# A change to a kernel

A Trainium2 kernel in raw Bass. Each change is traced through the code before it is run; then its result is given, and at the end why.

## The inputs

The reference program's inputs, by name, type and shape:

~~~text
L0_attn_x: float32 [8, 1024, 128]
L0_attn_w_wave: float32 [128, 24]
L0_attn_b_wave: float32 [24]
L0_attn_w_query: float32 [128, 128]
L0_attn_b_query: float32 [128]
L0_attn_key_weight: float32 [16]
L0_attn_w_se1: float32 [128, 32]
L0_attn_b_se1: float32 [32]
L0_attn_w_se2: float32 [32, 128]
L0_attn_b_se2: float32 [128]
L0_attn_w_out: float32 [128, 128]
L0_ffn_shared_w1: float32 [512, 128]
L0_ffn_shared_w2: float32 [128, 512]
L0_ffn_experts_w1: float32 [8, 512, 128]
L0_ffn_experts_w2: float32 [8, 128, 512]
L0_ffn_gate_w: float32 [8, 128]
~~~

## The kernel

This version passes the check below. Parts that the changes do not touch are left out, as marked.

~~~python
from contextlib import ExitStack
import concourse.bass as bass
from concourse import mybir
def build_program(nc, x, w_wave, b_wave, w_query, b_query, key_weight, w_se1, b_se1, w_se2, b_se2,
                  w_out, shared_w1, shared_w2, experts_w1, experts_w2, gate_w, out):
    F32, F32R, BF16 = mybir.dt.float32, mybir.dt.float32r, mybir.dt.bfloat16
    U32 = mybir.dt.uint32
    ALU = mybir.AluOpType
    ACT = mybir.ActivationFunctionType
    AX = mybir.AxisListType.X
    P = 128
    B, L, C = x.shape
    NT = L // P
    NH = w_wave.shape[1] // 3
    D = C // NH
    NW, NQ = w_wave.shape[1], w_query.shape[1]
    NP = NW + NQ
    MAXK = 16
    NK = MAXK + 1
    NE = experts_w1.shape[0]
    HID = experts_w1.shape[1]
    NHC = HID // P
    HALF = L // 2
    EPS = 1e-5
    LOW, HIGH = 264, 336
    MAGIC = float(3 * 2 ** 22)
    NU = 2 * (NE + 1)
    HB = P // 2
    NJ = L // HB
    def window(j):
        first, end = j * HB - LOW, j * HB + HIGH
        if first < 0:
            return 0, 0, 0, -(-end // P)
        if end > L:
            c = first // P
            return 0, c, c * P, NT - c
        copy = 1 if first % P == SHIFTS[1] else 2
        return copy, first // P, first, -(-(end - first) // P)
    SHIFTS = (0, (-LOW) % P, (HB - LOW) % P)
    SLOTS = [(j, i) for j in range(NJ) for i in range(window(j)[3])]
    SLOTS_BEFORE = [sum(window(k)[3] for k in range(j)) for j in range(NJ + 1)]
    NS = len(SLOTS)
    WMAX = P * max(window(j)[3] for j in range(NJ))
    MISS = -256.0
    UNITS_AFTER = (2, 2, 2, 2, 2, 2, 2, 1)
    NX, NWT = 2, 3
    ctx = ExitStack()
    with ctx:
        def sb(name, shape, dt=F32):
            return ctx.enter_context(nc.sbuf_tensor(name, shape, dt))
        def sem(name):
            return ctx.enter_context(nc.semaphore(name))
        ident = sb("ident", [P, P])
# ... lines 54 to 72 left out
        w1_hi = sb("w1_hi", [P, NE + 1, HID], F32R)
        w1_lo = sb("w1_lo", [P, NE + 1, HID], F32R)
        w2T = sb("w2T", [P, NE + 1, NHC, C])
# ... lines 76 to 108 left out
        denom = sb("denom", [P, NT * NH])
        rdenom = sb("rdenom", [P, NT * NH])
        samp = sb("samp", [P, 2, WMAX])
        place = sb("place", [P, 2, WMAX])
        above = sb("above", [HB, WMAX])
        dist = sb("dist", [P, 2, WMAX], F32R)
        miss = sb("miss", [HB + 2, 2, WMAX], F32R)
# ... lines 116 to 122 left out
        hidden = sb("hidden", [P, 2, NHC, HALF])
# ... lines 124 to 128 left out
        gap = sb("gap", [P, NT])
        gate12 = sb("gate12", [P, 2, NT])
        picked = logits
        shared = sb("shared", [P, 2 * (NE + 1) * HID])
        raw_w1 = shared[:, 0:(NE + 1) * HID].rearrange("p (e k d) -> p e k d", e=NE + 1, d=C)
        raw_w2 = shared[:, (NE + 1) * HID:].rearrange("p (e h) -> p e h", e=NE + 1)
        moved = shared[:, 0:2 * (NT - 1) * C].rearrange("p (a t c) -> p a t c", a=2, c=C)
        proj = shared[:, 5 * L:5 * L + NT * NP].rearrange("p (t n) -> p t n", t=NT)
        se_tanh, se_lin = shared[0:C // 4, 0:L], shared[0:C // 4, L:2 * L]
# ... lines 138 to 142 left out
        bank = [ctx.enter_context(nc.psum_tensor(f"bank{i}", [P, 512], F32)) for i in range(8)]
        turn = bank[0:NX]
        ahead_ps = bank[2]
        mixed = bank[3:5]
        misc = bank[4]
        up = bank[5:7]
        down = bank[7]
        NG = 5 * NT
        NR = 2 * NT + NT * NH
        MAX_AT = 2 * NG + 2 * NR
        names = ("setup_consts setup_act setup_dve raw_loaded small_loaded gate_turned "
                 "weights_turned weights_hi weights_free "
                 "x_loaded res_loaded var2_ready rstd2_ready var_ready rstd_ready xn_ready x_ready rows_moved xn_turned xnT_ready "
                 "proj_done proj_ready tanh_ready silu_ready wave_ready geometry geometry_twice "
# ... lines 157 to 162 left out
                 "logits_done logits_read gap_ready gap_tanh up_done silu_done down_done acc_done stored "
                 "dve_seq pool_seq").split()
        s = {n: sem(n) for n in names}
        max_rows = (s["max_rows_even"], s["max_rows_odd"])
        x_dram = x.rearrange("b (t p) c -> p (b t) c", p=P)
        out_dram = out.rearrange("b (t p) c -> p (b t) c", p=P)
        class Chain:
            def __init__(self, eng, sem):
                self.eng, self.sem, self.n = eng, sem, 0
            def __call__(self, ins):
                self.n += 1
                ins.then_inc(self.sem, 1)
            def wait(self):
                self.eng.wait_ge(self.sem, self.n)
        def clear_semaphores():
            with nc.Block(no_gpsimd_drain=True) as block:
                @block.sync
                def _(sp):
                    for n in names[0::5]:
                        sp.sem_clear(s[n])
                @block.gpsimd
                def _(pool):
                    for n in names[1::5]:
                        pool.sem_clear(s[n])
                @block.scalar
                def _(act):
                    for n in names[2::5]:
                        act.sem_clear(s[n])
                @block.vector
                def _(dve):
                    for n in names[3::5]:
                        dve.sem_clear(s[n])
                @block.tensor
                def _(pe):
                    for n in names[4::5]:
                        pe.sem_clear(s[n])
        def setup():
            with nc.Block() as block:
                @block.sync
                def _(sp):
                    sp.dma_start(x_in[:], x_dram[:, 0:NT, :]).then_inc(s["x_loaded"], 16)
                    for e in range(NE):
                        sp.dma_start(raw_w1[:, e], experts_w1[e].rearrange("(k p) d -> p k d", p=P)
                                     ).then_inc(s["raw_loaded"], 16)
                    sp.dma_start(raw_w1[:, NE], shared_w1.rearrange("(k p) d -> p k d", p=P)
                                 ).then_inc(s["raw_loaded"], 16)
                    sp.dma_start(raw_w2[:, 0:NE], experts_w2.rearrange("e d h -> d e h")
                                 ).then_inc(s["raw_loaded"], 16)
                    sp.dma_start(raw_w2[:, NE], shared_w2).then_inc(s["raw_loaded"], 16)
                    sp.wait_ge(s["x_loaded"], 16)
                @block.gpsimd
                def _(pool):
                    seq = Chain(pool, s["pool_seq"])
                    nc.gpsimd.memset(ident[:], 0.0)
                    seq(nc.gpsimd.memset(ident_bf[:], 0.0))
                    seq.wait()
                    for m in (ident, ident_bf):
                        nc.gpsimd.affine_select(out=m[:], in_=m[:], compare_op=ALU.not_equal, fill=1.0,
                                                base=0, pattern=[[-1, P]], channel_multiplier=1)
                    nc.gpsimd.memset(minus_half[:], -0.5)
                    iota = dict(allow_small_or_imprecise_dtypes=True)
                    nc.gpsimd.iota(rows[:], [[1, L]], base=0, channel_multiplier=0, **iota)
                    nc.gpsimd.iota(centers, [[P, NT]], base=0, channel_multiplier=1, **iota)
                    nc.gpsimd.iota(strides[:, 0:NK], [[1, NK]], base=0, channel_multiplier=0, **iota)
                    nc.gpsimd.iota(strides[:, NK:], [[-1, MAXK]], base=-1, channel_multiplier=0, **iota)
                    nc.gpsimd.iota(falling[:], [[-1, NK]], base=MAXK, channel_multiplier=0, **iota)
                    nc.gpsimd.iota(expert_ids[:], [[1, NE]], base=0, channel_multiplier=0,
                                   **iota).then_inc(s["setup_consts"], 1)
                @block.scalar
                def _(act):
                    small = [(w_proj[:, 0:NW], w_wave), (w_proj[:, NW:NP], w_query),
                             (bias_proj[:, 0:NW], b_wave.partition_broadcast(P)),
                             (bias_proj[:, NW:NP], b_query.partition_broadcast(P)),
                             (key_w[:, 0, :], key_weight.partition_broadcast(P)),
                             (se1_w[:], w_se1), (se2_w[:], w_se2),
                             (se1_b[:, 0:1], b_se1.rearrange("(p a) -> p a", a=1)),
                             (se2_b[:, 0:1], b_se2.rearrange("(p a) -> p a", a=1)),
                             (out_w[:], w_out), (gate_raw[:], gate_w)]
                    for dst, src in small:
                        act.dma_start(dst, src).then_inc(s["small_loaded"], 16)
                    for g in range(2 * (NE + 1)):
                        act.wait_ge(s["weights_turned"], g + 1)
                        e = g % (NE + 1)
                        dst = w1_hi[:, e, :] if g <= NE else w2T[:, e].rearrange("p k d -> p (k d)")
                        nc.scalar.activation(dst, turn[g % 2][:], ACT.Copy).then_inc(s["weights_hi"], 1)
                    act.wait_ge(s["gate_turned"], 1)
                    nc.scalar.activation(gate_wT[:], misc[:, 0:NE], ACT.Copy)
                @block.tensor
                def _(pe):
                    pe.wait_ge(s["setup_consts"], 1)
                    pe.wait_ge(s["raw_loaded"], 16 * (NE + 3))
                    for g in range(2 * (NE + 1)):
                        e = g % (NE + 1)
                        if g >= 2:
                            pe.wait_ge(s["weights_hi"], g - 1)
                            pe.wait_ge(s["weights_free"], min(g - 1, NE + 1))
                        for k in range(NHC):
                            src = raw_w1[:, e, k, :] if g <= NE else raw_w2[:, e, k * P:(k + 1) * P]
                            ins = nc.tensor.transpose(turn[g % 2][:, k * P:(k + 1) * P], src, ident[:])
                        ins.then_inc(s["weights_turned"], 1)
                    pe.wait_ge(s["small_loaded"], 16 * 11)
                    nc.tensor.transpose(misc[:, 0:NE], gate_raw[:], ident[0:NE, 0:NE]
                                        ).then_inc(s["gate_turned"], 1)
                @block.vector
                def _(dve):
                    for g in range(NE + 1):
                        dve.wait_ge(s["weights_hi"], g + 1)
                        nc.vector.tensor_tensor(w1_lo[:, g, :], turn[g % 2][:],
                                                w1_hi[:, g, :].bitcast(F32), ALU.subtract
                                                ).then_inc(s["weights_free"], 1)
                    dve.wait_ge(s["setup_consts"], 1)
                    for hf in range(2):
                        for i in range(2):
                            nc.vector.tensor_copy(pick[:, hf, i * HB:(i + 1) * HB], ident[:, hf * HB:(hf + 1) * HB])
                    nc.vector.tensor_tensor(half_ident[:], ident[:, 0:HB], ident[:, HB:P], ALU.add)
                    nc.vector.tensor_reduce(stats[:, 0, 0:2, 0:4], ident[:].rearrange(
                        "p (g q d) -> p q g d", q=2, d=D), AX, ALU.add).then_inc(s["dve_seq"], 1)
                    dve.wait_ge(s["dve_seq"], 1)
                    nc.vector.tensor_reduce(parity[:], stats[:, 0, 0:2, 0:4], AX, ALU.add)
                    for r in range(2):
                        for h in range(NH):
                            for i in range(2):
                                nc.vector.tensor_scalar(miss_diag[0:HB, r, h, i * HB:(i + 1) * HB],
                                                        ident[0:HB, 0:HB], MISS, None, ALU.mult)
                    for k in range(2):
                        nc.vector.tensor_scalar(miss[HB:HB + 2, k, :], rows[HB:HB + 2, 0:WMAX], 0.0, 1.0,
                                                ALU.mult, ALU.add)
                    dve.wait_ge(s["small_loaded"], 16 * 11)
                    for h in range(1, NH):
                        nc.vector.tensor_copy(key_w[:, h, :], key_w[:, 0, :])
                    nc.vector.tensor_scalar(se1_b[:, 1:2], se1_b[:, 0:1], 0.5, None, ALU.mult)
                    nc.vector.tensor_scalar(se2_b[:, 1:2], se2_b[:, 0:1], 0.5, None, ALU.mult)
                    nc.vector.tensor_scalar(out_w[:], out_w[:], 0.5, None, ALU.mult)
        def step(b, attention, ffn, ahead):
# ... lines 297 to 299 left out
            def ffn_units(n):
                for _ in range(n):
                    plan.extend(units.pop(0) if units else [])
            def begin(n):
                plan.extend([("exponent", n), ("exp", n)])
# ... lines 305 to 308 left out
            behind[2] += [("ffn head", 2), ("ffn head", 3)]
            for j, k in ((4, 0), (5, 1), (6, 2), (7, 3), (8, 4), (9, 5), (10, 6), (11, 7)):
                behind[j] += [("sums", k)]
            if ahead:
                behind[4] += [("ahead root", 0)]
                for j, k in ((3, 0), (5, 1), (6, 2), (7, 3), (8, 4), (9, 5), (10, 6), (12, 7), (13, 8), (14, 9)):
                    behind[j] += [("ahead", k)]
            plan.append(("ffn norm", 0))
            if attention:
# ... lines 318 to 342 left out
                            begin(n)
                            begun = n + 1
                    plan += unit[NHC:]
                for k in range(4):
                    plan.append(("post", k))
                    if k < 3:
                        ffn_units(1)
                    if k < 2 and ahead:
                        plan.append(("ahead", 10 + k))
# ... lines 352 to 361 left out
            def expert_of(m):
                return m // (NE + 1), (m - 1) % (NE + 1) if m % (NE + 1) else NE
            with nc.Block(no_gpsimd_drain=True) as block:
                @block.sync
                def _(sp):
                    def load_max_rows(t, done):
                        for part in range(2):
                            sp.dma_start(miss_diag[HB + part:HB + part + 1, t % 2].bitcast(F32),
                                         max_parts[t * NH:(t + 1) * NH, part, :].bitcast(F32)).then_inc(done, 16)
                    def store(hf):
                        sp.dma_start(out_dram[:, bass.ds((b - 1) * NT + hf * NT // 2, NT // 2), :],
                                     acc[:, hf * NT // 2:(hf + 1) * NT // 2]).then_inc(s["stored"], 16)
                    if attention:
                        sp.dma_start(x_res[:], x_dram[:, bass.ds(b * NT, NT), :]).then_inc(s["res_loaded"], 16)
                        for a in range(2):
                            r = SHIFTS[a + 1]
                            sp.dma_start(moved[0:P - r, a], xn[r:P, 0:NT - 1]).then_inc(s["rows_moved"], 16)
                            sp.dma_start(moved[P - r:P, a], xn[0:r, 1:NT]).then_inc(s["rows_moved"], 16)
                        if ahead:
                            sp.dma_start(x_in[:], x_dram[:, bass.ds((b + 1) % B * NT, NT), :]
                                         ).then_inc(s["x_loaded"], 16)
                        for t in range(2, NT):
                            sp.wait_ge(s["exponents"], SLOTS_BEFORE[2 * t - 2])
                            load_max_rows(t, max_rows[t % 2])
                    if ffn:
                        sp.wait_ge(s["acc_done"], NE + 1)
                        store(0)
                    if ahead:
                        sp.wait_ge(s["max_ready"], 1)
                        for t in range(2):
                            load_max_rows(t, s["first_rows"])
                    if ffn:
                        sp.wait_ge(s["acc_done"], 2 * (NE + 1))
                        store(1)
                        sp.wait_ge(s["stored"], 32)
                    if attention:
                        sp.wait_ge(max_rows[0], 16 * (NT - 2))
                        sp.wait_ge(max_rows[1], 16 * (NT - 2))
                        sp.wait_ge(s["rows_moved"], 64)
                        sp.wait_ge(s["res_loaded"], 16)
                    if ahead:
                        sp.wait_ge(s["first_rows"], 64)
                        if attention:
                            sp.wait_ge(s["x_loaded"], 16)
                @block.gpsimd
                def _(pool):
                    seq = Chain(pool, s["pool_seq"])
                    def reciprocal_root(a):
                        pool.wait_ge(s[("var_ready", "var2_ready")[a]], 1)
                        nc.gpsimd.tensor_tensor(rstd[:, a], var_eps[:, a], minus_half[:, a], ALU.pow
                                                ).then_inc(s[("rstd_ready", "rstd2_ready")[a]], 1)
                    def base(j, first=False):
                        _, _, lo, chunks = window(j)
                        w = chunks * P
                        k = j % 2
                        of = twice[:, k].rearrange("p (i t) -> p i t", t=NT)[:, :, j // 2:j // 2 + 1]
                        if first:
                            pool.wait_ge(s["geometry_out"], 1)
                            if attention:
                                pool.wait_ge(s["window_ready"], NJ - 2)
                        elif j >= 4:
                            pool.wait_ge(s["window_ready"], j - 3)
                        r = samp[:, k, 0:w]
                        seq(nc.gpsimd.tensor_scalar(r, rows[:, lo:lo + w], of[:, 3], of[:, 4], ALU.mult, ALU.add))
                        seq.wait()
                        seq(nc.gpsimd.tensor_scalar(r, r, MAGIC, MAGIC - MAXK, ALU.add, ALU.max))
                        seq.wait()
                        seq(nc.gpsimd.tensor_scalar(r, r, MAGIC + MAXK, MAGIC, ALU.min, ALU.subtract))
                        seq.wait()
                        nc.gpsimd.tensor_scalar(place[:, k, 0:w], r, of[:, 0], of[:, 2], ALU.mult, ALU.add
                                                ).then_inc(s["first_candidates" if first else "candidates"], 1)
                    def terms(part):
                        a = part % 2
                        v = sums[:, a].rearrange("p (t h) k -> p t h k", t=NT)
                        if part < 2:
                            seq(nc.gpsimd.tensor_tensor(
                                v, (slope_s[:], slope_e)[a].unsqueeze(3).broadcast_to([P, NT, NH, NK]),
                                kept[:].unsqueeze(2).broadcast_to([P, NT, NH, NK]), ALU.mult))
                        elif part < 4:
                            seq.wait()
                            nc.gpsimd.tensor_tensor(
                                v, v, neg_max[:].unsqueeze(3).broadcast_to([P, NT, NH, NK]), ALU.add
                                ).then_inc(s["sums_ready"], 1)
                        else:
                            pool.wait_ge(s["sums_exp"], 1)
                            nc.gpsimd.tensor_tensor(
                                v, v, some[:].unsqueeze(2).broadcast_to([P, NT, NH, NK]), ALU.mult
                                ).then_inc(s["sums_masked"], 1)
                    for what, n in plan:
                        if what == "ffn norm" and n == 0:
                            reciprocal_root(1)
                        elif what == "ahead root":
                            reciprocal_root(0)
                        elif what == "ahead" and n == 11:
                            base(0, first=True)
                            base(1, first=True)
                        elif what == "base":
                            base(n)
                        elif what == "sums" and n != 4 and n != 7:
                            terms(n if n < 4 else n - 1)
                @block.scalar
                def _(act):
                    def copy(dst, src):
                        return nc.scalar.activation(dst, src, ACT.Copy)
                    def ffn_head():
                        for i in range(2):
                            act.wait_ge(s["xn2_turned"], i + 1)
                            copy(xT_hi[:, i * HALF:(i + 1) * HALF], up[i][:]).then_inc(s["hi_ready"], 1)
                            copy(xn2T[:, i * HALF:(i + 1) * HALF], up[i][:]).then_inc(s["xn2T_ready"], 1)
                    def gap_tanh():
                        act.wait_ge(s["gap_ready"], 1)
                        nc.scalar.activation(gap[:], gap[:], ACT.Tanh, scale=0.5).then_inc(s["gap_tanh"], 1)
                    def prepare(part):
                        if part in (2, 3):
                            i = part - 2
                            act.wait_ge(s["xn_turned"], i + 1)
                            copy(next_xT[:, i * HALF:(i + 1) * HALF], ahead_ps[:]).then_inc(s["xnT_ready"], 1)
                        elif part == 7:
                            act.wait_ge(s["proj_ready"], 3)
                            if attention:
                                act.wait_ge(s["wide_ready"], 1)
                            nc.scalar.activation(half_tanh, proj, ACT.Tanh, scale=0.5
                                                 ).then_inc(s["tanh_ready"], 1)
                        elif part == 11:
                            if attention:
                                act.wait_ge(s["mixed_slot"], NS)
                            act.wait_ge(s["x_ready"], 1)
                            copy(xn[:], x_in[:])
                        elif part == 8:
                            act.wait_ge(s["silu_ready"], 1)
                            wv = proj[:, :, 0:NW].rearrange("p t (k h) -> p t k h", k=3)
                            nc.scalar.activation(wave[:, :, 0:3:2, :], wv[:, :, 0:3:2, :], ACT.Tanh, scale=0.5)
                            nc.scalar.activation(wave[:, :, 1, :], wv[:, :, 1, :], ACT.Tanh
                                                 ).then_inc(s["wave_ready"], 1)
                    def exps(n):
                        act.wait_ge(s["exponents"], n + 1)
                        if n >= NWT:
                            act.wait_ge(s["mixed_slot"], n - NWT + 1)
                        nc.scalar.activation(weightT[:, n % NWT], turn[n % NX][:], ACT.Exp
                                             ).then_inc(s["weights_ready"], 1)
                    def sums_exp():
                        act.wait_ge(s["sums_ready"], 2)
                        flat = sums[:].rearrange("p a n k -> p (a n k)")
                        nc.scalar.activation(flat, flat, ACT.Exp).then_inc(s["sums_exp"], 1)
                    def unit(n):
                        m, k = n // NHC, n % NHC
                        if m >= 2 and k == 0:
                            act.wait_ge(s["down_done"], m - 1)
                        act.wait_ge(s["up_done"], n + 1)
                        nc.scalar.activation(hidden[:, m % 2, k, :], up[n % 2][:], ACT.Silu
                                             ).then_inc(s["silu_done"], 1)
                    def post(part):
                        for i in range(2):
                            half = slice(i * HALF, (i + 1) * HALF)
                            if part == 1:
                                act.wait_ge(s["se1_done"], i + 1)
                                nc.scalar.activation(se_tanh[:, half], mixed[i][0:C // 4, :], ACT.Tanh,
                                                     scale=0.5, bias=se1_b[:, 1:2]).then_inc(s["se1_tanh"], 1)
                            elif part == 2:
                                act.wait_ge(s["se2_done"], i + 1)
                                nc.scalar.activation(se_gate[:, half], turn[i][:], ACT.Tanh,
                                                     scale=0.5, bias=se2_b[:, 1:2]).then_inc(s["se2_tanh"], 1)
                            elif part == 3:
                                act.wait_ge(s["out_done"], i + 1)
                                nc.scalar.activation(out_tanh[:, half], turn[i][:], ACT.Tanh,
                                                     scale=0.5).then_inc(s["out_tanh_ready"], 1)
                    for what, n in plan:
                        if what == "ffn head" and n == 0:
                            ffn_head()
                        elif what == "ffn head" and n == 2:
                            gap_tanh()
# ... lines 533 to 543 left out
                def _(pe):
                    def turn_all(src, banks, signal):
                        for i, ps in enumerate(banks):
                            turn_four(lambda t: src(4 * i + t), ps, signal)
                    def turn_four(src, ps, signal):
                        for t in range(4):
                            ins = nc.tensor.transpose(ps[:, t * P:(t + 1) * P], src(t), ident[:])
                        ins.then_inc(s[signal], 1)
                    def ffn_turn():
                        pe.wait_ge(s["xn2_ready"], 1)
                        turn_all(lambda t: xn2[:, t, :], up, "xn2_turned")
                    def ffn_logits():
                        pe.wait_ge(s["xn2T_ready"], 2)
                        for t in range(NT):
                            ins = nc.tensor.matmul(down[:, t * NE:(t + 1) * NE], xn2T[:, t * P:(t + 1) * P],
                                                   gate_wT[:], start=True, stop=True)
                        ins.then_inc(s["logits_done"], 1)
# ... lines 561 to 581 left out
                    def geometry_twice():
                        pe.wait_ge(s["geometry"], 1)
                        pe.wait_ge(s["proj_ready"], 3)
                        for hf in range(2):
                            ins = nc.tensor.matmul(ahead_ps[:, hf * NG:(hf + 1) * NG], pick[:, hf, :], token[:, 0:NG],
                                                   start=True, stop=True)
                        ins.then_inc(s["geometry_twice"], 1)
                    def params_twice():
                        pe.wait_ge(s["params"], 1)
                        pe.wait_ge(s["geometry_out"], 1)
                        for hf in range(2):
                            nc.tensor.matmul(ahead_ps[:, 2 * NG + hf * NR:2 * NG + (hf + 1) * NR], pick[:, hf, :],
                                             token[:, NG:NG + NR], start=True, stop=True)
                        nc.tensor.transpose(ahead_ps[0:NT * NH, MAX_AT:MAX_AT + P],
                                            neg_max[:].rearrange("p t h -> p (t h)"), ident[:]
                                            ).then_inc(s["params_twice"], 1)
# ... lines 598 to 641 left out
                    def unit_down(m):
                        _, e = expert_of(m)
                        pe.wait_ge(s["silu_done"], NHC * (m + 1))
                        if m == 0:
                            pe.wait_ge(s["logits_read"], 1)
# ... lines 647 to 654 left out
                    def post(part):
# ... lines 656 to 661 left out
                        for i in range(2):
# ... lines 663 to 668 left out
                                pe.wait_ge(s["se1_ready"], i + 1)
                                nc.tensor.matmul(turn[i][:], se2_w[:], se_lin[:, half],
                                                 start=True, stop=True).then_inc(s["se2_done"], 1)
                            else:
                                pe.wait_ge(s["gated"], i + 1)
                                for t in range(4):
                                    col = i * HALF + t * P
                                    ins = nc.tensor.matmul(turn[i][:, t * C:(t + 1) * C], xnT[:, col:col + P],
                                                           out_w[:], start=True, stop=True)
                                ins.then_inc(s["out_done"], 1)
                    for what, n in plan:
                        if what == "ffn head" and n == 0:
                            ffn_turn()
                        elif what == "ffn head" and n == 1:
                            ffn_logits()
# ... lines 684 to 696 left out
                def _(dve):
                    seq = Chain(dve, s["dve_seq"])
                    V = nc.vector
                    def step_of(ins):
                        seq(ins)
                        seq.wait()
                    def over(a, n):
                        return a.unsqueeze(2).broadcast_to([P, a.shape[1], n])
                    def norm(a, src, var_done):
                        for t in range(NT):
                            ins = V.bn_stats(stats[:, a, t, :], src[:, t, :])
                        step_of(ins)
                        for t in range(NT):
                            ins = V.bn_aggr(mean_var[:, a, t, :], stats[:, a, t, :])
                        step_of(ins)
                        V.tensor_scalar(var_eps[:, a], mean_var[:, a, :, 1], EPS, None, ALU.add
                                        ).then_inc(s[var_done], 1)
                    def normalize(a, src, dst, rstd_done, done):
                        dve.wait_ge(s[rstd_done], 1)
                        for t in range(NT):
                            ins = V.tensor_scalar(dst[:, t, :], src[:, t, :], mean_var[:, a, t, 0:1],
                                                  rstd[:, a, t:t + 1], ALU.subtract, ALU.mult)
                        ins.then_inc(s[done], 1)
# ... lines 720 to 733 left out
                    def gate_table():
                        dve.wait_ge(s["gap_tanh"], 1)
                        V.tensor_scalar(gate12[:, 0], gap[:], -0.5, 0.5, ALU.mult, ALU.add)
                        step_of(V.tensor_scalar(gate12[:, 1], gap[:], 0.5, 0.5, ALU.mult, ALU.add))
                        for i, dst in enumerate((gates, picked)):
                            step_of(V.tensor_tensor(dst[:], expert_ids[:].unsqueeze(1).broadcast_to([P, NT, NE]),
                                                    over(top_idf[:, :, i], NE), ALU.is_equal))
                            step_of(V.tensor_tensor(dst[:], dst[:], over(gate12[:, i], NE), ALU.mult))
                        seq(V.tensor_tensor(gates[:], gates[:], picked[:], ALU.add))
                    def ffn_low():
                        for i in range(2):
                            half = slice(i * HALF, (i + 1) * HALF)
                            dve.wait_ge(s["hi_ready"], i + 1)
                            dve.wait_ge(s["xn2T_ready"], i + 1)
                            V.tensor_tensor(xT_lo[:, half], xn2T[:, half], xT_hi[:, half].bitcast(F32),
                                            ALU.subtract).then_inc(s["lo_ready"], 1)
# ... lines 750 to 779 left out
                    def silus():
                        dve.wait_ge(s["tanh_ready"], 1)
                        step_of(V.tensor_scalar(half_tanh, half_tanh, 0.5, 0.5, ALU.mult, ALU.add))
                        V.tensor_tensor(proj, proj, half_tanh, ALU.mult).then_inc(s["silu_ready"], 1)
                        dve.wait_ge(s["silu_ready"], 1)
                        qw = half_tanh[:, :, 0:NQ]
                        step_of(V.tensor_tensor(qw, proj[:, :, NW:NP],
                                                key_w[:].rearrange("p h d -> p (h d)").unsqueeze(1).broadcast_to([P, NT, NQ]),
                                                ALU.mult))
                        seq(V.tensor_reduce(qk[:], qw.rearrange("p t (h d) -> p t h d", d=D), AX, ALU.add))
# ... lines 790 to 836 left out
                    def parameters_twice():
# ... lines 838 to 845 left out
                        V.tensor_tensor(max_parts[:, 1, :], ahead_ps[0:NT * NH, MAX_AT:MAX_AT + P],
                                        max_parts[:, 0, :].bitcast(F32), ALU.subtract).then_inc(s["max_ready"], 1)
                        seq.wait()
                        low = slope_parts[HB:P]
                        step_of(V.tensor_tensor(low, late[HB:P, :, 2 * NT:], low.bitcast(F32), ALU.subtract))
                    def base(j, first=False):
# ... lines 852 to 855 left out
                        if first:
                            dve.wait_ge(s["first_candidates"], j + 1)
                            seq.wait()
                        else:
                            dve.wait_ge(s["candidates"], j - 1)
                        wait_exponents(j, first)
                        p, d = place[0:HB, k, 0:w], dist[:, k, 0:w]
                        bits = samp[:, k, 0:w].bitcast(U32)
                        seq(V.tensor_scalar(bits, bits, 0x7FFFFFFF, None, ALU.bitwise_and))
                        step_of(V.scalar_tensor_tensor(p, p, of[0:HB, 1], rows[0:HB, lo:lo + w],
# ... lines 866 to 868 left out
                        V.scalar_tensor_tensor(miss[0:HB, k, 0:w], p, 0.0, above[:, 0:w], ALU.is_lt, ALU.add
                                               ).then_inc(s["first_windows" if first else "window_ready"], 1)
                    def wait_exponents(j, first):
                        if not first:
                            dve.wait_ge(s["exponents"], SLOTS_BEFORE[j - 1])
                        elif attention:
                            dve.wait_ge(s["exponents"], SLOTS_BEFORE[NJ - 1 + j])
                    def slopes(j, first=False):
                        wait_exponents(j, first)
                        part = slope_parts[:, j % 2, j // 2 * NH:(j // 2 + 1) * NH].bitcast(F32)
                        V.tensor_tensor(slope_diag[:, j % 2], half_ident[:].unsqueeze(1).broadcast_to([P, NH, HB]),
                                        over(part, HB), ALU.mult
                                        ).then_inc(s["first_windows" if first else "slopes_ready"], 1)
                    def denominators():
                        dve.wait_ge(s["sums_masked"], 2)
                        step_of(V.tensor_reduce(sum_zu[:], sums[:], AX, ALU.add))
                        step_of(V.scalar_tensor_tensor(denom[:], sum_zu[:, 0], 1e-8, sum_zu[:, 1], ALU.mult, ALU.add))
                        step_of(V.reciprocal(rdenom[:], denom[:]))
                        V.tensor_copy(rdenom_wide, over(rdenom[:], D)).then_inc(s["wide_ready"], 1)
                    def gather(t):
                        dve.wait_ge(s["mixed_slot"], SLOTS_BEFORE[2 * t + 2])
                        part = mixed[t % 2][:, 0:2 * P].rearrange("p (j q l) -> p q j l", j=2, q=2)
                        dst = xnT[:, t * P:(t + 1) * P].rearrange("p (j l) -> p j l", j=2)
                        step_of(V.tensor_scalar(dst, part[:, 0], parity[:, 0:1], None, ALU.mult))
                        V.scalar_tensor_tensor(dst, part[:, 1], parity[:, 1:2], dst, ALU.mult, ALU.add
                                               ).then_inc(s["gathered"], 1)
# ... lines 895 to 912 left out
                    def post(part):
# ... lines 914 to 921 left out
                        for i in range(2):
# ... lines 923 to 930 left out
                                dve.wait_ge(s["se2_tanh"], i + 1)
                                V.scalar_tensor_tensor(xnT[:, half], se_gate[:, half], 1.0, xnT[:, half],
                                                       ALU.add, ALU.mult).then_inc(s["gated"], 1)
                            else:
                                if i == 0:
                                    dve.wait_ge(s["res_loaded"], 16)
                                dve.wait_ge(s["out_tanh_ready"], i + 1)
# ... lines 938 to 941 left out
                                                       x_res[:, 4 * i:4 * i + 4, :].rearrange("p t c -> p (t c)"),
                                                       ALU.mult, ALU.add)
                    for what, n in plan:
                        if what == "ffn norm" and n == 0:
                            norm(1, x1, "var2_ready")
                        elif what == "ffn norm":
                            normalize(1, x1, xn2, "rstd2_ready", "xn2_ready")
# ... lines 949 to 976 left out
_INS = ['L0_attn_x', 'L0_attn_w_wave', 'L0_attn_b_wave', 'L0_attn_w_query', 'L0_attn_b_query',
# ... lines 978 to 980 left out
def kernel(**inputs):
# ... lines 982 to 986 left out
    for name in _INS:
        a = np.ascontiguousarray(inputs[name])
        arrays[f"in_{name}"] = a
        args.append(nc.dram_tensor(f"in_{name}", a.shape, mybir.dt.from_np(a.dtype), kind="ExternalInput").ap())
    shape = inputs['L0_attn_x'].shape
    result = nc.dram_tensor("out_x", shape, mybir.dt.float32, kind="ExternalOutput").ap()
# ... lines 993 to 996 left out
~~~

## The check

Each version is built for the chip and then run in the instruction-level simulator with its race detector on. The run must end, and the outputs must be finite and agree with the reference within bounds. A version can fail by a data race, a semaphore race, a deadlock, NaN or inf, wrong values, a read of memory that it has not written, or a refusal by the build. The simulator fills memory that was never written with NaN and refuses most reads of bytes that still belong to an earlier tile.

## Change 1, to the kernel above

~~~diff
--- before.py
+++ after.py
@@ -109,7 +109,7 @@
         denom = sb("denom", [P, NT * NH])
         rdenom = sb("rdenom", [P, NT * NH])
         samp = sb("samp", [P, 2, WMAX])
-        place = sb("place", [P, 2, WMAX])
+        place = sb("place", [HB, WMAX])
         above = sb("above", [HB, WMAX])
         dist = sb("dist", [P, 2, WMAX], F32R)
         miss = sb("miss", [HB + 2, 2, WMAX], F32R)
@@ -129,9 +129,8 @@
         gap = sb("gap", [P, NT])
         gate12 = sb("gate12", [P, 2, NT])
         picked = logits
-        shared = sb("shared", [P, 2 * (NE + 1) * HID])
-        raw_w1 = shared[:, 0:(NE + 1) * HID].rearrange("p (e k d) -> p e k d", e=NE + 1, d=C)
-        raw_w2 = shared[:, (NE + 1) * HID:].rearrange("p (e h) -> p e h", e=NE + 1)
+        raw = hidden[:].rearrange("p a k n -> p (a k) n")
+        shared = sb("shared", [P, 9 * L])
         moved = shared[:, 0:2 * (NT - 1) * C].rearrange("p (a t c) -> p a t c", a=2, c=C)
         proj = shared[:, 5 * L:5 * L + NT * NP].rearrange("p (t n) -> p t n", t=NT)
         se_tanh, se_lin = shared[0:C // 4, 0:L], shared[0:C // 4, L:2 * L]
@@ -147,10 +146,11 @@
         misc = bank[4]
         up = bank[5:7]
         down = bank[7]
+        NGW = 2 * (NE + 1)
         NG = 5 * NT
         NR = 2 * NT + NT * NH
         MAX_AT = 2 * NG + 2 * NR
-        names = ("setup_consts setup_act setup_dve raw_loaded small_loaded gate_turned "
+        names = ("setup_consts setup_act setup_dve raw_loaded_even raw_loaded_odd small_loaded gate_turned "
                  "weights_turned weights_hi weights_free "
                  "x_loaded res_loaded var2_ready rstd2_ready var_ready rstd_ready xn_ready x_ready rows_moved xn_turned xnT_ready "
                  "proj_done proj_ready tanh_ready silu_ready wave_ready geometry geometry_twice "
@@ -163,6 +163,7 @@
                  "logits_done logits_read gap_ready gap_tanh up_done silu_done down_done acc_done stored "
                  "dve_seq pool_seq").split()
         s = {n: sem(n) for n in names}
+        raw_loaded = (s["raw_loaded_even"], s["raw_loaded_odd"])
         max_rows = (s["max_rows_even"], s["max_rows_odd"])
         x_dram = x.rearrange("b (t p) c -> p (b t) c", p=P)
         out_dram = out.rearrange("b (t p) c -> p (b t) c", p=P)
@@ -201,14 +202,6 @@
                 @block.sync
                 def _(sp):
                     sp.dma_start(x_in[:], x_dram[:, 0:NT, :]).then_inc(s["x_loaded"], 16)
-                    for e in range(NE):
-                        sp.dma_start(raw_w1[:, e], experts_w1[e].rearrange("(k p) d -> p k d", p=P)
-                                     ).then_inc(s["raw_loaded"], 16)
-                    sp.dma_start(raw_w1[:, NE], shared_w1.rearrange("(k p) d -> p k d", p=P)
-                                 ).then_inc(s["raw_loaded"], 16)
-                    sp.dma_start(raw_w2[:, 0:NE], experts_w2.rearrange("e d h -> d e h")
-                                 ).then_inc(s["raw_loaded"], 16)
-                    sp.dma_start(raw_w2[:, NE], shared_w2).then_inc(s["raw_loaded"], 16)
                     sp.wait_ge(s["x_loaded"], 16)
                 @block.gpsimd
                 def _(pool):
@@ -240,36 +233,16 @@
                              (out_w[:], w_out), (gate_raw[:], gate_w)]
                     for dst, src in small:
                         act.dma_start(dst, src).then_inc(s["small_loaded"], 16)
-                    for g in range(2 * (NE + 1)):
-                        act.wait_ge(s["weights_turned"], g + 1)
-                        e = g % (NE + 1)
-                        dst = w1_hi[:, e, :] if g <= NE else w2T[:, e].rearrange("p k d -> p (k d)")
-                        nc.scalar.activation(dst, turn[g % 2][:], ACT.Copy).then_inc(s["weights_hi"], 1)
                     act.wait_ge(s["gate_turned"], 1)
                     nc.scalar.activation(gate_wT[:], misc[:, 0:NE], ACT.Copy)
                 @block.tensor
                 def _(pe):
                     pe.wait_ge(s["setup_consts"], 1)
-                    pe.wait_ge(s["raw_loaded"], 16 * (NE + 3))
-                    for g in range(2 * (NE + 1)):
-                        e = g % (NE + 1)
-                        if g >= 2:
-                            pe.wait_ge(s["weights_hi"], g - 1)
-                            pe.wait_ge(s["weights_free"], min(g - 1, NE + 1))
-                        for k in range(NHC):
-                            src = raw_w1[:, e, k, :] if g <= NE else raw_w2[:, e, k * P:(k + 1) * P]
-                            ins = nc.tensor.transpose(turn[g % 2][:, k * P:(k + 1) * P], src, ident[:])
-                        ins.then_inc(s["weights_turned"], 1)
                     pe.wait_ge(s["small_loaded"], 16 * 11)
                     nc.tensor.transpose(misc[:, 0:NE], gate_raw[:], ident[0:NE, 0:NE]
                                         ).then_inc(s["gate_turned"], 1)
                 @block.vector
                 def _(dve):
-                    for g in range(NE + 1):
-                        dve.wait_ge(s["weights_hi"], g + 1)
-                        nc.vector.tensor_tensor(w1_lo[:, g, :], turn[g % 2][:],
-                                                w1_hi[:, g, :].bitcast(F32), ALU.subtract
-                                                ).then_inc(s["weights_free"], 1)
                     dve.wait_ge(s["setup_consts"], 1)
                     for hf in range(2):
                         for i in range(2):
@@ -309,6 +282,9 @@
             behind[2] += [("ffn head", 2), ("ffn head", 3)]
             for j, k in ((4, 0), (5, 1), (6, 2), (7, 3), (8, 4), (9, 5), (10, 6), (11, 7)):
                 behind[j] += [("sums", k)]
+            if attention and not ffn:
+                for g in range(NGW):
+                    behind[1 + g // 2] += [("weights", g)]
             if ahead:
                 behind[4] += [("ahead root", 0)]
                 for j, k in ((3, 0), (5, 1), (6, 2), (7, 3), (8, 4), (9, 5), (10, 6), (12, 7), (13, 8), (14, 9)):
@@ -343,9 +319,9 @@
                             begin(n)
                             begun = n + 1
                     plan += unit[NHC:]
-                for k in range(4):
+                for k in range(5):
                     plan.append(("post", k))
-                    if k < 3:
+                    if k < 4:
                         ffn_units(1)
                     if k < 2 and ahead:
                         plan.append(("ahead", 10 + k))
@@ -426,9 +402,7 @@
                         seq.wait()
                         seq(nc.gpsimd.tensor_scalar(r, r, MAGIC, MAGIC - MAXK, ALU.add, ALU.max))
                         seq.wait()
-                        seq(nc.gpsimd.tensor_scalar(r, r, MAGIC + MAXK, MAGIC, ALU.min, ALU.subtract))
-                        seq.wait()
-                        nc.gpsimd.tensor_scalar(place[:, k, 0:w], r, of[:, 0], of[:, 2], ALU.mult, ALU.add
+                        nc.gpsimd.tensor_scalar(r, r, MAGIC + MAXK, MAGIC, ALU.min, ALU.subtract
                                                 ).then_inc(s["first_candidates" if first else "candidates"], 1)
                     def terms(part):
                         a = part % 2
@@ -463,6 +437,22 @@
                 def _(act):
                     def copy(dst, src):
                         return nc.scalar.activation(dst, src, ACT.Copy)
+                    def load_weights(batch):
+                        for g in range(4 * batch, min(4 * batch + 4, NGW)):
+                            e = g % (NE + 1)
+                            w1, w2 = (experts_w1[e], experts_w2[e]) if e < NE else (shared_w1, shared_w2)
+                            src = w1.rearrange("(k p) d -> p k d", p=P) if g <= NE else w2
+                            dst = raw[:, g % 8, :]
+                            if g <= NE:
+                                dst = dst.rearrange("p (k d) -> p k d", d=C)
+                            act.dma_start(dst, src).then_inc(raw_loaded[batch % 2], 16)
+                    def keep_weights(g):
+                        act.wait_ge(s["weights_turned"], g + 1)
+                        e = g % (NE + 1)
+                        dst = w1_hi[:, e, :] if g <= NE else w2T[:, e].rearrange("p k d -> p (k d)")
+                        copy(dst, up[g % 2][:]).then_inc(s["weights_hi"], 1)
+                        if g % 4 == 3:
+                            load_weights(g // 4 + 2)
                     def ffn_head():
                         for i in range(2):
                             act.wait_ge(s["xn2_turned"], i + 1)
@@ -521,12 +511,17 @@
                                 act.wait_ge(s["se2_done"], i + 1)
                                 nc.scalar.activation(se_gate[:, half], turn[i][:], ACT.Tanh,
                                                      scale=0.5, bias=se2_b[:, 1:2]).then_inc(s["se2_tanh"], 1)
-                            elif part == 3:
+                            elif part == 3 + i:
                                 act.wait_ge(s["out_done"], i + 1)
                                 nc.scalar.activation(out_tanh[:, half], turn[i][:], ACT.Tanh,
                                                      scale=0.5).then_inc(s["out_tanh_ready"], 1)
+                    if attention and not ffn:
+                        load_weights(0)
+                        load_weights(1)
                     for what, n in plan:
-                        if what == "ffn head" and n == 0:
+                        if what == "weights":
+                            keep_weights(n)
+                        elif what == "ffn head" and n == 0:
                             ffn_head()
                         elif what == "ffn head" and n == 2:
                             gap_tanh()
@@ -549,6 +544,16 @@
                         for t in range(4):
                             ins = nc.tensor.transpose(ps[:, t * P:(t + 1) * P], src(t), ident[:])
                         ins.then_inc(s[signal], 1)
+                    def turn_weights(g):
+                        if g % 4 == 0:
+                            pe.wait_ge(raw_loaded[g // 4 % 2], 16 * (4 * (g // 8) + min(4, NGW - g)))
+                        if g >= 2:
+                            pe.wait_ge(s["weights_hi"], g - 1)
+                            pe.wait_ge(s["weights_free"], min(g - 1, NE + 1))
+                        for k in range(NHC):
+                            ins = nc.tensor.transpose(up[g % 2][:, k * P:(k + 1) * P],
+                                                      raw[:, g % 8, k * P:(k + 1) * P], ident[:])
+                        ins.then_inc(s["weights_turned"], 1)
                     def ffn_turn():
                         pe.wait_ge(s["xn2_ready"], 1)
                         turn_all(lambda t: xn2[:, t, :], up, "xn2_turned")
@@ -669,7 +674,7 @@
                                 pe.wait_ge(s["se1_ready"], i + 1)
                                 nc.tensor.matmul(turn[i][:], se2_w[:], se_lin[:, half],
                                                  start=True, stop=True).then_inc(s["se2_done"], 1)
-                            else:
+                            elif part == 3 + i:
                                 pe.wait_ge(s["gated"], i + 1)
                                 for t in range(4):
                                     col = i * HALF + t * P
@@ -677,7 +682,9 @@
                                                            out_w[:], start=True, stop=True)
                                 ins.then_inc(s["out_done"], 1)
                     for what, n in plan:
-                        if what == "ffn head" and n == 0:
+                        if what == "weights":
+                            turn_weights(n)
+                        elif what == "ffn head" and n == 0:
                             ffn_turn()
                         elif what == "ffn head" and n == 1:
                             ffn_logits()
@@ -859,7 +866,8 @@
                         else:
                             dve.wait_ge(s["candidates"], j - 1)
                         wait_exponents(j, first)
-                        p, d = place[0:HB, k, 0:w], dist[:, k, 0:w]
+                        p, d = place[:, 0:w], dist[:, k, 0:w]
+                        step_of(V.tensor_scalar(p, samp[0:HB, k, 0:w], of[0:HB, 0], of[0:HB, 2], ALU.mult, ALU.add))
                         bits = samp[:, k, 0:w].bitcast(U32)
                         seq(V.tensor_scalar(bits, bits, 0x7FFFFFFF, None, ALU.bitwise_and))
                         step_of(V.scalar_tensor_tensor(p, p, of[0:HB, 1], rows[0:HB, lo:lo + w],
@@ -931,7 +939,7 @@
                                 dve.wait_ge(s["se2_tanh"], i + 1)
                                 V.scalar_tensor_tensor(xnT[:, half], se_gate[:, half], 1.0, xnT[:, half],
                                                        ALU.add, ALU.mult).then_inc(s["gated"], 1)
-                            else:
+                            elif part == 3 + i:
                                 if i == 0:
                                     dve.wait_ge(s["res_loaded"], 16)
                                 dve.wait_ge(s["out_tanh_ready"], i + 1)
@@ -942,7 +950,11 @@
                                                        x_res[:, 4 * i:4 * i + 4, :].rearrange("p t c -> p (t c)"),
                                                        ALU.mult, ALU.add)
                     for what, n in plan:
-                        if what == "ffn norm" and n == 0:
+                        if what == "weights" and n <= NE:
+                            dve.wait_ge(s["weights_hi"], n + 1)
+                            V.tensor_tensor(w1_lo[:, n, :], up[n % 2][:], w1_hi[:, n, :].bitcast(F32),
+                                            ALU.subtract).then_inc(s["weights_free"], 1)
+                        elif what == "ffn norm" and n == 0:
                             norm(1, x1, "var2_ready")
                         elif what == "ffn norm":
                             normalize(1, x1, xn2, "rstd2_ready", "xn2_ready")
~~~

### Trace

1. The hunks, in diff order.
- `place` shrinks from `[P, 2, WMAX]` to `[HB, WMAX]`.
- `raw_w1`/`raw_w2` leave `shared`. `raw` becomes a view of `hidden`, and `shared` is sized `9 * L`.
- `NGW` is added; `raw_loaded` splits into even and odd semaphores.
- `setup` loses the weight DMAs, transposes, copies and subtracts.
- `("weights", g)` items enter `behind[1 + g // 2]` when `attention and not ffn`.
- `post` runs five parts, and `ffn_units(1)` follows four of them.
- Pool `base` drops its last op, and the `candidates` increment moves to the clamp.
- ACT gains `load_weights` and `keep_weights`, PE gains `turn_weights`, DVE gains the `w1_lo` subtract. All use `up` in place of `turn`.
- `post` on ACT, PE and DVE uses `part == 3 + i`.
- DVE `base` computes `p` itself.

2. Sizes. `x_res[:, 4 * i:4 * i + 4, :]` over two halves gives NT = 8, L = 1024, HALF = 512. Four `P`-wide transposes fill a bank and a whole bank is copied into `w1_hi[:, e, :]`, so NHC = 4 and HID = 512; four `C`-wide outputs give C = 128. The input list gives `L0_ffn_experts_w1` as [8, 512, 128], so NE = 8 and NGW = 18. Old `shared` is 2·9·512 = 9216 floats; the new one is 9·1024 = 9216. Every remaining view of it therefore keeps its room. `place` only shrinks, so SBUF does not grow.

3. `raw` is `[P, 8, 512]`. A w1 destination is `[P, 4, 128]`, matching the `(k p) d -> p k d` source; a w2 source is `[128, 512]`. The transpose reads `raw[:, g % 8, k*P:(k+1)*P]`, the same data as `raw_w1[:, e, k, :]` or `raw_w2[:, e, k*P:...]`. Index e = 8 picks the shared pair. Shapes and contents agree.

4. Do the load counts match? Batches 0 and 1 bring 64 to even and 64 to odd. PE at g = 0 waits even ≥ 64, at g = 4 odd ≥ 64. `keep_weights(3)` issues batch 2 (g 8 to 11): even reaches 128, and g = 8 waits 16·(4+4) = 128. `keep_weights(7)` issues batch 3, and g = 12 waits odd ≥ 128. `keep_weights(11)` issues g 16 and 17: even reaches 160, and g = 16 waits 16·(8+2) = 160. `keep_weights(15)` has `range(20, 18)`, empty. Each threshold is the exact total.

5. Could a later batch's increments fill an earlier wait? The Trainium skill's DMA page warns of two DMAs in flight on one semaphore, since only the full count means landed. Batch 2 is issued only after ACT passed `weights_turned` ≥ 4, which PE raises after its even ≥ 64 wait. Batch 4 likewise follows g = 11, past the 128 wait. Within a batch all four are waited for together. No partial count is accepted.

6. Could batch 2 overwrite slots 0 to 3 while they are being read? The increment sits on the last transpose of each g, and the TensorE page says matmuls complete in program order. `act.wait_ge(s["weights_turned"], g + 1)` with g = 3 precedes the DMA. Slots 4 to 7 are freed the same way at g = 7, and slots 0 and 1 for batch 4 at g = 11.

7. Banks `up[0]` and `up[1]`. PE at g = 2 waits `weights_hi` ≥ 1 and `weights_free` ≥ 1, so both readers of g = 0 are done. At g = 10 it waits 9 and 9: ACT and DVE finished g = 8. At g = 11 it waits 10 and 9: g = 9 is w2, which DVE does not read. At g = 17 it waits 16 and 9. DVE waits `weights_hi` ≥ n + 1, so ACT's read of that bank has ended before DVE's begins. Nine subtracts give exactly 9. Other users of `up` in the printed code are FFN parts. Whether the filtering of FFN items when `ffn` is false touches "weights" lies in omitted plan lines; the call sites are also not printed.

8. Can the new items deadlock? On one item PE transposes, ACT copies, DVE subtracts; PE at g looks back to g − 2. The initial loads come before ACT's plan loop, and batch 2 is issued at item 3, ahead of PE's need at item 8. Every printed wait of these items points to the same or an earlier item. Items 0 to 17 land in `behind[1]` to `behind[9]`, and the list already takes index 14. Pool's printed chain ignores "weights". DVE for n > NE falls into its chain, whose tail is not printed.

9. Waits removed from `setup`: PE still waits `setup_consts` before using `ident`, and `small_loaded` before the gate transpose; DVE still waits `setup_consts`. `raw_loaded` has no leftover waiter there. Both new names are in `names`, so the strided clears cover them, and PE consumes all their DMAs inside the step. `hidden` is next written by `unit`, which belongs to an FFN step after this one, and `w1_lo`, `w2T` are likewise read first by FFN.

10. Pool `base`: the third clamp waits `seq`, then increments `candidates`. DVE waits for it, then computes `p` from `samp[0:HB, k, 0:w]` with `of[0:HB, 0]` and `of[0:HB, 2]`, under `step_of`, so the write is waited for before the `scalar_tensor_tensor` reads `p`, and before `bits` overwrites `samp` in place. All operands start at partition 0. `of[0:HB, 1]` was already read there, so `of` exists. Arithmetic is the same multiply and add in fp32.

11. Can Pool refill `samp[k]` early? Pool `base(j)` for j ≥ 4 waits `window_ready` ≥ j − 3, raised by DVE `base(j − 2)`'s last op, after every `samp` read. First bases wait 14 = NJ − 2 with attention. The new read sits inside that span.

12. `place` now has one buffer. Does `base(j)` write `p` while `base(j − 1)` reads it in its final `miss` op? Both are DVE. The Trainium skill's PSUM page calls the VectorE queue strict FIFO, and the vector page's documented hazard without a wait is a read after a write; here the older instruction reads and the later one writes, with the reads streaming first. The old hazard with Pool's writes to `place` vanished, since Pool no longer touches it. Lines between the two printed parts of `base` are omitted, so any other use of `place` there cannot be seen.

13. `post`. Part 3 does i = 0 and part 4 does i = 1 on PE, ACT and DVE alike. PE waits `gated` 1 then 2; ACT `out_done` 1 then 2; DVE `out_tanh_ready` 1 then 2, with `res_loaded` waited at part 3. `turn[1]` keeps its se2 result until `gated` ≥ 2, after ACT consumed it. The fourth `ffn_units(1)` takes one more unit if the list still holds one, and adds nothing if it is empty. Old `else` branches become exact tests, so part 4 does not repeat half 0.

14. Weighing: no fault found in printed lines. The riskiest new access is the reload of `raw` slots under running transposes, closed by `act.wait_ge(s["weights_turned"], g + 1)` ahead of `load_weights`. The remaining doubt is single-buffered `place` and the omitted plan lines. A pass is forecast.

Verdict before the run: it passes the check (chance of passing: 86 in 100).

### Result

The version failed with a data race.

~~~text
RaceCondition: Single-core race (core 0)
WRITE(place) without proper synchronization with prior op READ(place) which is DVE instruction #127, but this WRITE is only synchronized with DVE instructions through #126.
Prior Instruction I-458 : DVE TensorScalarPtr wait:S[dve_seq]>=29 out=[dt.float32r@miss_set:[[1280, 64], [1, 384]]] in=[dt.float32@place_set:[[640, 64], [1, 384]], 0, dt.float32@above_set:[[640, 64], [1, 384]]] op0=AluOpType.is_lt reverse0=False op1=AluOpType.add reverse1=False apply_transpose=False is_tensor_scalar_addr=False is_scalar_tensor_tensor=True is_tensor_tensor_scan=False negate_second_output=False  update:S[first_windows]++1
Current Instruction I-462 : DVE TensorScalarPtr wait:S[dve_seq]>=29 out=[dt.float32@place_set:[[640, 64], [1, 512]]] in=[dt.float32@samp_set+640:[[1280, 64], [1, 512]], dt.float32@twice_set+56:[[112, 64], [1, 1]], dt.float32@twice_set+72:[[112, 64], [1, 1]]] op0=AluOpType.mult reverse0=False op1=AluOpType.add reverse1=False apply_transpose=False is_tensor_scalar_addr=False is_scalar_tensor_tensor=False is_tensor_tensor_scan=False negate_second_output=False  update:S[dve_seq]++1
~~~

## Trying a fix

The message sets the write of `place` in I-462 against DVE instruction #127, the read in I-458. I-458 is the last op of `base(0, first=True)`: 384 columns, incrementing `first_windows`. I-462 is the added multiply in `base(1, first=True)`: 512 columns, samp offset 640. Its `dve_seq` wait is 29, the value I-458 already had, because I-458 does not count on `dve_seq`. Queue order alone does not finish the read, contrary to step 12. The line `place = sb("place", [HB, WMAX])` gave both parities the same bytes. A repair can separate them, wait for #127 or put an explicit drain between. A `first_windows` count depends on left-out call order, since `slopes` increments it too. Two buffers on 64 partitions need no count; every later `base` has the same slip and is mended too.

~~~diff
--- before.py
+++ after.py
@@ -110,5 +110,5 @@
         rdenom = sb("rdenom", [P, NT * NH])
         samp = sb("samp", [P, 2, WMAX])
-        place = sb("place", [HB, WMAX])
+        place = sb("place", [HB, 2, WMAX])
         above = sb("above", [HB, WMAX])
         dist = sb("dist", [P, 2, WMAX], F32R)
@@ -867,5 +867,5 @@
                             dve.wait_ge(s["candidates"], j - 1)
                         wait_exponents(j, first)
-                        p, d = place[:, 0:w], dist[:, k, 0:w]
+                        p, d = place[:, k, 0:w], dist[:, k, 0:w]
                         step_of(V.tensor_scalar(p, samp[0:HB, k, 0:w], of[0:HB, 0], of[0:HB, 2], ALU.mult, ALU.add))
                         bits = samp[:, k, 0:w].bitcast(U32)
~~~

Adjacent bases now use different bytes. Before a parity returns, the `step_of` waits of the base between them have counted DVE ops issued after the old read, so that read is covered. Per partition `place` takes what it took before the change, and `shared` stayed at 9216 floats, so space should hold. The remaining risk is a second fault in the weight items or the split `post`, hidden behind this early stop; none is visible, so a pass is likely. Chance of passing: 85 in 100.

The patched version passed the check.

The run confirms that separate halves remove the reported race and that no other fault stops the check; the patched version was not run on a chip. The patch cures the fault but gives up the single-buffered `place`; its 64 partitions stay. "every later `base` has the same slip" is too wide: with attention, `base(0, first=True)` was already ordered by Pool's `pool.wait_ge(s["window_ready"], NJ - 2)`, 14 increments. Whether the other later calls slipped rests on left-out plan lines: a counted DVE op issued between two calls and waited for before the second call's write would also have ordered them.

## Why change 1 failed

The rule comes from the message: here the write needs a wait or an explicit drain that covers the earlier read, even on one engine. Before the change `place[:, k, 0:w]` kept neighbouring calls apart, and Pool's wait for `window_ready` >= j - 3 ordered reuse from j = 4.

Chip harm is unclear. The Trainium skill's VectorE page lets an op that is not held start before the pipe empties; its measured stale cases are reads after writes.

The trace in hindsight. Step 12 went wrong. It asked exactly the right question, then closed it with "strict FIFO" and "the older instruction reads and the later one writes, with the reads streaming first". FIFO issue was taken as the ordering the checker needs, and a page that measures read-after-write was taken to clear write-after-read.

The printed code showed the gap: the last op of `base` ends in `.then_inc(s["first_windows" if first else "window_ready"], 1)`, not in `seq`, and the `step_of` on the next call's first write waits only after that write. From j = 4, Pool's `candidates` path reaches only `base(j - 2)`.

What step 13's fourth `ffn_units(1)` adds rests on unprinted unit bookkeeping. The counts in steps 4, 7 and 11 recount correctly. Step 14's "no fault found in printed lines" inherits the error of step 12, and it ranks the guarded `raw` reload above the single-buffered `place`. The runs showed no second fault.

To carry over. When a double-buffered scratch tensor becomes single, find the last reader of the previous call and check that its semaphore increment, or that of a later compute instruction on the same engine, is waited for, directly or through another engine's wait, before the next write, or that an explicit drain stands between, even when both run on VectorE.
